# A change to a kernel

A Trainium2 kernel in raw Bass for eight cores. Each change is traced through the code before it is run; then its result is given, and at the end why.

## The reference

~~~python
import numpy as np
import jax
import jax.numpy as jnp
def _softmax(x, axis=-1):
    return jax.nn.softmax(x, axis=axis)
def _gelu(x):
    return jax.nn.gelu(x, approximate=True)
def _silu(x):
    return jax.nn.silu(x)
def _sigmoid(x):
    return jax.nn.sigmoid(x)
def _layernorm(x, axis=-1, eps=1e-5):
    m = jnp.mean(x, axis=axis, keepdims=True)
    v = jnp.var(x, axis=axis, keepdims=True)
    return (x - m) / jnp.sqrt(v + eps)
def _scatter_add(tgt, idx, src, axis=0):
    return tgt.at[idx].add(src)
def _segment_sum(src, seg, n):
    return jax.ops.segment_sum(src, seg, n)
kernel_name = 'mk_seq_preln_d1_jaxref_2048_9ac964'
def setup_inputs(seed: int = 0):
    np.random.seed(seed)
    _w = jnp.asarray
    def _L0_attn_setup():
        import jax, jax.numpy as jnp
        import numpy as np
        D_MODEL = 2048
        N_HEADS = 16
        N_KV_HEADS = 4
        HEAD_DIM = D_MODEL // N_HEADS
        ROPE_BASE = 10000.0
        def _rope_tables(T, head_dim):
            half = head_dim // 2
            theta = 1.0 / ROPE_BASE ** (jnp.arange(half, dtype=jnp.float32) / half)
            m = jnp.arange(T, dtype=jnp.float32)
            freqs = jnp.outer(m, theta)
            return (jnp.cos(freqs), jnp.sin(freqs))
        def _apply_rope(x, cos, sin):
            half = x.shape[-1] // 2
            x1, x2 = (x[..., :half], x[..., half:])
            cos = cos[None, None, :, :]
            sin = sin[None, None, :, :]
            return jnp.concatenate([x1 * cos - x2 * sin, x1 * sin + x2 * cos], axis=-1)
        key = jax.random.key(seed)
        ks = jax.random.split(key, 5)
        B, T = (4, 2048)
        x = jax.random.normal(ks[0], (B, T, D_MODEL), dtype=jnp.float32)
        Wq = jax.random.normal(ks[1], (D_MODEL, N_HEADS * HEAD_DIM), dtype=jnp.float32) * 0.02
        Wk = jax.random.normal(ks[2], (D_MODEL, N_KV_HEADS * HEAD_DIM), dtype=jnp.float32) * 0.02
        Wv = jax.random.normal(ks[3], (D_MODEL, N_KV_HEADS * HEAD_DIM), dtype=jnp.float32) * 0.02
        Wo = jax.random.normal(ks[4], (N_HEADS * HEAD_DIM, D_MODEL), dtype=jnp.float32) * (0.02 / np.sqrt(2.0))
        return {'x': x, 'Wq': Wq, 'Wk': Wk, 'Wv': Wv, 'Wo': Wo}
    _L0_attn_in = _L0_attn_setup()
    def _L0_ffn_setup():
        import jax, jax.numpy as jnp
        import numpy as np
        TOP_K = 8
        NEG_INF = -1000000000.0
        key = jax.random.key(seed)
        ks = jax.random.split(key, 6)
        B, S, H, I, E, G, GS = (1, 2048, 2048, 1408, 64, 8, 8)
        sc = 0.02
        return {'hidden_states': jax.random.normal(ks[0], (B, S, H), jnp.float32), 'gate_w': jax.random.normal(ks[1], (E, H), jnp.float32) * sc, 'mask_up_w': jax.random.normal(ks[2], (G, H, GS), jnp.float32) * sc, 'gate_proj_w': jax.random.normal(ks[3], (G, I, H), jnp.float32) * sc, 'up_proj_w': jax.random.normal(ks[4], (G, I, H), jnp.float32) * sc, 'down_proj_w': jax.random.normal(ks[5], (G, H, I), jnp.float32) * sc, 'inv_map': jnp.arange(G * GS, dtype=jnp.int64).reshape(G, GS)}
    _L0_ffn_in = _L0_ffn_setup()
    _d = {
        "L0_attn_x": _L0_attn_in["x"],
        "L0_attn_Wq": _L0_attn_in["Wq"],
        "L0_attn_Wk": _L0_attn_in["Wk"],
        "L0_attn_Wv": _L0_attn_in["Wv"],
        "L0_attn_Wo": _L0_attn_in["Wo"],
        "L0_ffn_gate_w": _L0_ffn_in["gate_w"],
        "L0_ffn_mask_up_w": _L0_ffn_in["mask_up_w"],
        "L0_ffn_gate_proj_w": _L0_ffn_in["gate_proj_w"],
        "L0_ffn_up_proj_w": _L0_ffn_in["up_proj_w"],
        "L0_ffn_down_proj_w": _L0_ffn_in["down_proj_w"],
        "L0_ffn_inv_map": _L0_ffn_in["inv_map"],
    }
    _x0 = _d["L0_attn_x"]
    _d["L0_attn_x"] = jax.random.normal(jax.random.fold_in(jax.random.key(seed), 1), (4, 2048, 2048), dtype=_x0.dtype)
    del _x0
    return _d
def reference(L0_attn_x, L0_attn_Wq, L0_attn_Wk, L0_attn_Wv, L0_attn_Wo, L0_ffn_gate_w, L0_ffn_mask_up_w, L0_ffn_gate_proj_w, L0_ffn_up_proj_w, L0_ffn_down_proj_w, L0_ffn_inv_map):
    def _L0_attn_ref(x, Wq, Wk, Wv, Wo):
        import jax, jax.numpy as jnp
        import numpy as np
        D_MODEL = 2048
        N_HEADS = 16
        N_KV_HEADS = 4
        HEAD_DIM = D_MODEL // N_HEADS
        ROPE_BASE = 10000.0
        def _rope_tables(T, head_dim):
            half = head_dim // 2
            theta = 1.0 / ROPE_BASE ** (jnp.arange(half, dtype=jnp.float32) / half)
            m = jnp.arange(T, dtype=jnp.float32)
            freqs = jnp.outer(m, theta)
            return (jnp.cos(freqs), jnp.sin(freqs))
        def _apply_rope(x, cos, sin):
            half = x.shape[-1] // 2
            x1, x2 = (x[..., :half], x[..., half:])
            cos = cos[None, None, :, :]
            sin = sin[None, None, :, :]
            return jnp.concatenate([x1 * cos - x2 * sin, x1 * sin + x2 * cos], axis=-1)
        B, T, C = x.shape
        groups = N_HEADS // N_KV_HEADS
        q = (x @ Wq).reshape(B, T, N_HEADS, HEAD_DIM).transpose(0, 2, 1, 3)
        k = (x @ Wk).reshape(B, T, N_KV_HEADS, HEAD_DIM).transpose(0, 2, 1, 3)
        v = (x @ Wv).reshape(B, T, N_KV_HEADS, HEAD_DIM).transpose(0, 2, 1, 3)
        cos, sin = _rope_tables(T, HEAD_DIM)
        q = _apply_rope(q, cos, sin)
        k = _apply_rope(k, cos, sin)
        k = jnp.repeat(k, groups, axis=1)
        v = jnp.repeat(v, groups, axis=1)
        scale = 1.0 / np.sqrt(HEAD_DIM)
        scores = jnp.einsum('bhqd,bhkd->bhqk', q, k) * scale
        pos = jnp.arange(T)
        dist = jnp.minimum(pos[None, :] - pos[:, None], 0).astype(jnp.float32)
        slopes = 2.0 ** (-8.0 * jnp.arange(1, N_HEADS + 1, dtype=jnp.float32) / N_HEADS)
        alibi = slopes[:, None, None] * dist[None, :, :]
        scores = scores + alibi[None]
        causal = pos[None, :] > pos[:, None]
        scores = jnp.where(causal[None, None], -jnp.inf, scores)
        weights = jax.nn.softmax(scores, axis=-1)
        out = jnp.einsum('bhqk,bhkd->bhqd', weights, v)
        out = out.transpose(0, 2, 1, 3).reshape(B, T, N_HEADS * HEAD_DIM)
        return out @ Wo
    def _L0_ffn_ref(hidden_states, gate_w, mask_up_w, gate_proj_w, up_proj_w, down_proj_w, inv_map):
        import jax, jax.numpy as jnp
        import numpy as np
        TOP_K = 8
        NEG_INF = -1000000000.0
        B, S, H = hidden_states.shape
        x = hidden_states.reshape(-1, H)
        N = x.shape[0]
        E = gate_w.shape[0]
        scores = jax.nn.softmax(x @ gate_w.T, axis=-1)
        topk_w, topk_idx = jax.lax.top_k(scores, TOP_K)
        w_e = jnp.zeros((N, E), x.dtype).at[jnp.arange(N)[:, None], topk_idx].add(topk_w)
        flat = w_e[:, inv_map]
        scalar = flat.sum(-1)
        soft = jax.nn.softmax(jnp.where(flat == 0, NEG_INF, flat), axis=-1)
        xg = x[:, None, :] + jnp.einsum('ngi,ghi->ngh', soft, mask_up_w)
        g = jnp.einsum('ngh,gih->ngi', xg, gate_proj_w)
        u = jnp.einsum('ngh,gih->ngi', xg, up_proj_w)
        a = jax.nn.silu(g) * u
        d = jnp.einsum('ngi,ghi->ngh', a, down_proj_w)
        y = jnp.einsum('ng,ngh->nh', scalar, d)
        return y.reshape(B, S, H)
    x = L0_attn_x
    x = x + _L0_attn_ref(_layernorm(x, axis=-1), L0_attn_Wq, L0_attn_Wk, L0_attn_Wv, L0_attn_Wo)
    x = x + _L0_ffn_ref(_layernorm(x, axis=-1), L0_ffn_gate_w, L0_ffn_mask_up_w, L0_ffn_gate_proj_w, L0_ffn_up_proj_w, L0_ffn_down_proj_w, L0_ffn_inv_map)
    return x
~~~

## The kernel

This version passes the check below. Parts that the changes do not touch are left out, as marked.

~~~python
import numpy as np
import ml_dtypes
import concourse.bass as bass
import concourse.mybir as mybir
from concourse.bass_utils import run_bass_kernel_spmd
try:
    from concourse import compiler_utils as _cu
    _flags = _cu.get_compiler_flags()
    _nf = [f.replace("--enable-ldw-opt=false", "--enable-ldw-opt=true")
           for f in _flags]
    if _nf != _flags:
        _cu.set_compiler_flags(_nf)
except Exception:
    pass
F32 = mybir.dt.float32
# ... lines 16 to 19 left out
AX = mybir.AxisListType
BF = ml_dtypes.bfloat16
B, T, D = 4, 2048, 2048
NH, NKV, HD = 16, 4, 128
# ... lines 24 to 29 stand in the diff
HEADS = [15, 5, 14, 4, 13, 3, 12, 2, 11, 1, 10, 6, 9, 7, 8, 0]
def _key_tiles(h):
    n_own = sum(1 for d in range(8) if _SLOPES[h] * max(256 * d - 127, 0) < 150.0)
    n_oth = sum(1 for d in range(8) if _SLOPES[h] * (256 * d + 1) < 150.0)
    out = []
    for d in range(0, 8, 2):
        for kb, n in ((0, n_own), (8, n_oth)):
# ... lines 37 to 39 left out
            elif n - d == 1:
# ... lines 41 to 45 left out
def _f32(a):
    return np.ascontiguousarray(a, dtype=np.float32)
def stage_host(inputs):
    x = np.asarray(inputs["L0_attn_x"], dtype=np.float32)
    gate_w = _f32(inputs["L0_ffn_gate_w"])
    mask_up = _f32(inputs["L0_ffn_mask_up_w"])
    inv_map = np.asarray(inputs["L0_ffn_inv_map"]).astype(np.int32)
    muta = np.ascontiguousarray(mask_up.transpose(0, 2, 1).reshape(G * GS, D))
    gmask = np.zeros((4, 32, 8), np.float32)
# ... lines 55 to 63 stand in the diff
        "Wk": _f32(_f32(inputs["L0_attn_Wk"]).reshape(16, 128, 4, 128).transpose(2, 1, 0, 3)),
        "Wv": _f32(_f32(inputs["L0_attn_Wv"]).reshape(2, 8, 128, 512).transpose(0, 2, 1, 3)),
        "Wo": _f32(_f32(inputs["L0_attn_Wo"]).reshape(16, 128, 4, 512).transpose(2, 1, 0, 3)),
        "gate_w": gate_w,
        "mutaT": muta,
        "wgu": wgu, "wdn": wdn,
        "inv_flat": inv_map.reshape(1, E),
        "IDN_F32": np.eye(128, dtype=np.float32),
        "ones_row": np.ones((1, 64), np.float32),
        "iota64": np.arange(64, dtype=np.float32).reshape(64, 1),
        "Sg8": gmask,
    }
    slopes = 2.0 ** (-8.0 * np.arange(1, NH + 1, dtype=np.float32) / NH)
    kpos = np.arange(128, dtype=np.float32) - 63.5
    alibi = np.zeros((128, NH, 2, 8), np.float32)
# ... lines 79 to 113 left out
AV_FIRST = {}
# ... lines 115 to 121 left out
    until, at = [], 8.0
    for t in range(NT):
        rates = [(need - at) / (m - t + 1) for m, need in marks if m >= t]
        at = min(at + max(rates + [0.0]), 8.0 * min(TILES[t][0] + NQT, NH))
        until.append(int(at + 0.999))
    return until
Q_UNTIL = _q_parts_until()
def _ot_after():
    after, nxt = {}, 0
    for t in range(NT + 2):
        parts = Q_UNTIL[min(t, NT - 1)]
        if nxt < NH and t >= T0[nxt + 1] + 3 and parts % 4 == 0:
            after[t] = nxt
            nxt += 1
    return after, nxt
# ... lines 137 to 139 left out
def build():
    nc = bass.Bass("TRN2", target_bir_lowering=False)
    dr = {}
    def din(name, shape, dtype):
        dr[name] = nc.dram_tensor(name, list(shape), dtype, kind="ExternalInput").ap()
    din("x_perm", (T, D), F32)
    din("Wq", (16, 128, 16, 128), F32)
# ... lines 147 to 153 stand in the diff
    din("Sg8", (128, 8), F32)
# ... lines 155 to 160 stand in the diff
    ARF = AR.ap().bitcast(F32)
    def bfv(off_b, n):
        assert off_b % 2 == 0
        return ARB[:, off_b // 2: off_b // 2 + n]
    def f32v(off_b, n):
        assert off_b % 4 == 0
        return ARF[:, off_b // 4: off_b // 4 + n]
    XLN = bfv(0, 16 * 2048)
    PSB = [bfv(65536 + 2048 * k, 1024) for k in range(4)]
    QT = [bfv(73728 + 2048 * k, 1024) for k in range(NQT)]
    COS2K = f32v(81920, 2048); SIN2K = f32v(90112, 2048)
    OT = bfv(98304, 16 * 1024)
    KT = bfv(147456, 4 * 2048)
    VA = bfv(163840, 16 * 4 * 130).rearrange("p (tt kv f) -> p tt kv f", kv=4, f=130)
# ... lines 175 to 178 left out
    WK = bfv(65536, 4 * 2048).rearrange("p (kv hh f) -> p kv hh f", hh=16, f=128)
    QCOS = f32v(180480, 512); QSIN = f32v(182528, 512)
    ON = [bfv(184576 + 2048 * k, 1024).rearrange("p (j f) -> p j f", f=128) for k in range(2)]
# ... lines 182 to 184 left out
    XLN2 = bfv(65536, 16 * 1024).rearrange("p (hh t) -> p hh t", t=1024)
    WO = [bfv(131072 + 16384 * k, 16 * 512).rearrange("p (dh n) -> p dh n", n=512) for k in range(2)]
    XT = f32v(163840, 2048).rearrange("p (hh t) -> p hh t", t=128)
# ... lines 188 to 195 left out
    SOFT4 = f32v(176896, 256)
    MX = f32v(175104, 64)
    RST = f32v(175360, 128)
    XNF = f32v(180224, 2048)
# ... lines 200 to 207 stand in the diff
    def cst(nbytes):
        nonlocal co
        o = co
# ... lines 211 to 213 left out
    SOFTT = bfv(alibi_off, 2048).rearrange("p (u t) -> p u t", t=1024)
    ALIBI = f32v(alibi_off, 256)
    TRI = bfv(alibi_off + 1024, 128)
    IDNB = bfv(alibi_off + 1280, 128)
# ... lines 218 to 220 left out
    SOFTG = bfv(softg_off, 1024)
# ... lines 222 to 233 left out
    PS = [nc.alloc_psum_tensor(f"PS{k}", [128, 1024], F32).ap() for k in range(4)]
# ... lines 235 to 246 left out
    x_c = dr["x_perm"].rearrange("(tt p) (dc n) -> tt dc p n", p=128, n=512)
    o_r = out.rearrange("(tt p) d -> tt p d", p=128)
    BANK = [PS[k // 2][:, (k % 2) * 512:(k % 2) * 512 + 512] for k in range(8)]
    SETA = (PS[0], PS[1])
    SETB = (PS[2], PS[3])
    XBANK = [PS[0].bitcast(BF16)[:, 1024 * k:1024 * k + 1024] for k in range(2)]
    QBANK = BANK[7]
    QBANK_BF = PS[3].bitcast(BF16)[:, 1024:2048]
    def sem(name):
        return nc.alloc_semaphore(name)
    const_ld = sem("const_ld"); inv_ld = sem("inv_ld")
    gw_ld = sem("gw_ld"); muta_ld = sem("muta_ld")
    x_ld = [sem(f"x_ld{k}") for k in range(4)]
    xb_ld = [sem(f"xb_ld{k}") for k in range(4)]
    wv_ld = sem("wv_ld"); wk_ld = [sem(f"wk_ld{k}") for k in range(4)]
# ... lines 262 to 268 stand in the diff
    ln_ln = sem("ln_ln"); ln_rstd = sem("ln_rstd"); ln_nmr = sem("ln_nmr")
    x_normed = sem("x_normed"); x_tposed = sem("x_tposed"); xln_done = sem("xln_done")
    v_mm = sem("v_mm"); v_done = sem("v_done"); v_ones = sem("v_ones"); v_ready = sem("v_ready")
    k_mm = sem("k_mm"); k_raw = sem("k_raw")
    k_cos = sem("k_cos"); k_sin = sem("k_sin"); k_done = sem("k_done")
    q_mm = sem("q_mm"); q_raw = sem("q_raw")
    q_cos = sem("q_cos"); q_sin = sem("q_sin"); q_done = sem("q_done")
    sc_done = sem("sc_done"); p_exp = sem("p_exp"); av_done = sem("av_done")
    o_recip = sem("o_recip"); o_norm = sem("o_norm"); o_tposed = sem("o_tposed"); ot_done = sem("ot_done")
    inv_mm = sem("inv_mm"); pid_done = sem("pid_done")
    gw_mm = sem("gw_mm"); gw_done = sem("gw_done")
    wo_mm = sem("wo_mm"); x1_add = sem("x1_add"); x1_st = sem("x1_st"); x1_mv = sem("x1_mv")
    ln2_ln = sem("ln2_ln"); ln2_rstd = sem("ln2_rstd"); ln2_nmr = sem("ln2_nmr")
    xn_done = sem("xn_done"); xn_tposed = sem("xn_tposed"); xt_done = sem("xt_done")
    xln2_done = sem("xln2_done")
    lg_mm = sem("lg_mm"); lgt_done = sem("lgt_done"); lg_tposed = sem("lg_tposed"); lg_done = sem("lg_done")
    rt_max = sem("rt_max"); rt_neg = sem("rt_neg")
    rt_sum = sem("rt_sum"); rt_exp = sem("rt_exp"); rt_wu = sem("rt_wu"); rt_rs = sem("rt_rs")
    rt_ws = sem("rt_ws"); ws_done = sem("ws_done"); rt_e2 = sem("rt_e2"); rt_n2 = sem("rt_n2")
    rt_den = sem("rt_den"); soft_done = sem("soft_done"); soft_tposed = sem("soft_tposed")
    softt_done = sem("softt_done")
# ... lines 290 to 295 stand in the diff
              (IOTA64[0:64, :], dr["iota64"]),
              (SG8, dr["Sg8"])]
    NCONST = 16 * len(CONSTS)
    def sync_program(sy):
        sy.dma_start(out=IDNB, in_=dr["IDN_BF"]).then_inc(id_ld, 16)
        for tt in range(16):
            if tt >= 4:
                sy.wait_ge(x_normed, tt - 3)
            sy.dma_start(out=XL[tt % 4], in_=x_r[tt]).then_inc(x_ld[tt % 4], 16)
            if tt == 3:
                for dst, src in CONSTS:
                    sy.dma_start(out=dst, in_=src).then_inc(const_ld, 16)
            if tt % 3 == 1 and tt >= 4:
                c = tt // 3 - 1
                cols = slice(512 * c, 512 * c + 512)
                sy.dma_start(out=COS2K[:, cols], in_=dr["COS2_K"][:, cols]).then_inc(tab_ld[c], 16)
                sy.dma_start(out=SIN2K[:, cols], in_=dr["SIN2_K"][:, cols]).then_inc(tab_ld[c], 16)
        sy.wait_ge(o_norm, 3 * NH)
        sy.dma_start(out=GWRAW[0:64, :], in_=dr["gate_w"]).then_inc(gw_ld, 16)
        sy.wait_ge(o_tposed, NH)
        for w in range(32):
            dc, tt = w // 8, w % 8
# ... lines 318 to 323 stand in the diff
            sy.dma_start(out=o_r[tt][:, hc * 512:(hc + 1) * 512],
                         in_=X1[:, tt, hc * 512:(hc + 1) * 512]).then_inc(out_st, 16)
        sy.wait_ge(out_st, 32 * 16)
    def gpsimd_program(gp):
        gp.wait_ge(x_ld[2], 16)
        for k in range(2):
            gp.dma_start(out=WV[k], in_=dr["Wv"][k]).then_inc(wv_ld, 16)
        for kv in range(4):
            if kv == 0:
                gp.wait_ge(wv_ld, 32)
            else:
                gp.wait_ge(x_ld[kv - 1], 32)
            gp.dma_start(out=WK[:, kv, :, :], in_=dr["Wk"][kv]).then_inc(wk_ld[kv], 16)
        gp.dma_start(out=INVF[0:1, 0:64], in_=dr["inv_flat"]).then_inc(inv_ld, 16)
        gp.wait_ge(x_ld[3], 48)
        for i in range(NH):
            if i == 1:
                gp.wait_ge(v_mm, 16)
            elif i >= 2:
                gp.wait_ge(q_mm, 2 * (i - 1))
            gp.dma_start(out=WSL[i % 2].rearrange("p (hh q) -> p hh q", q=128),
                         in_=dr["Wq"][HEADS[i]]).then_inc(wq_ld[i % 2], 16)
        for dc in range(4):
            if dc == 1:
                gp.wait_ge(sc_done, NT)
# ... lines 349 to 356 stand in the diff
            for r in range(4):
# ... lines 358 to 382 stand in the diff
                    gp.wait_ge(down_mm, 8 * (m + 1))
                    fetch_down(m + 2)
    def tensor_program(te):
        te.wait_ge(id_ld, 16)
        def x_transpose(tt):
            te.wait_ge(x_normed, tt + 1)
            for half in range(2):
# ... lines 390 to 392 left out
                for j in range(8):
                    hh = 8 * half + j
                    ins = nc.tensor.transpose(XBANK[half][:, j * 128:(j + 1) * 128],
                                              XN[tt % 2][:, hh * 128:(hh + 1) * 128], IDNB)
                ins.then_inc(x_tposed, 1)
        def v_tile(tt):
# ... lines 399 to 403 left out
            for hh in range(16):
                ins = nc.tensor.matmul(BANK[2 + tt % 2], XLN[:, hh * 2048 + tt * 128:hh * 2048 + tt * 128 + 128],
                                       WV[hh // 8][:, hh % 8, :], start=(hh == 0), stop=(hh == 15))
            ins.then_inc(v_mm, 1)
        def k_unit(u):
# ... lines 409 to 414 left out
            for hh in range(16):
                ins = nc.tensor.matmul(BANK[4 + u % 3], WK[:, kv, hh, :],
                                       XLN[:, hh * 2048 + c * 512:hh * 2048 + c * 512 + 512],
                                       start=(hh == 0), stop=(hh == 15))
            ins.then_inc(k_mm, 1)
        def q_part(k):
# ... lines 421 to 426 left out
            for hh in range(4 * part, 4 * part + 4):
                ins = nc.tensor.matmul(
# ... lines 429 to 433 left out
        def scores(t):
# ... lines 435 to 447 left out
            for m in range(m0, m1):
# ... lines 449 to 452 left out
                ins = nc.tensor.matmul(sc[:, at:at + n], KT[:, key:key + 128],
# ... lines 454 to 456 left out
        def weighted_values(t):
# ... lines 458 to 461 left out
            for dd in range(nd):
# ... lines 463 to 465 left out
                for m in _keys_at(tile, dd):
                    j = m + d + dd
                    first = (t, dd, m) == AV_FIRST[i, j // 3]
# ... lines 469 to 471 left out
                    ins = nc.tensor.matmul(BANK[4 + j // 3][:, (j % 3) * 129:(j % 3) * 129 + 129],
# ... lines 473 to 475 left out
        def turn_output(i):
# ... lines 477 to 481 left out
            for j in range(8):
                ins = nc.tensor.transpose(QBANK_BF[:, j * 128:(j + 1) * 128], ON[i % 2][:, j, :], IDNB)
# ... lines 484 to 496 left out
        for t in range(NT + 2):
            if t < NT:
                scores(t)
                parts = range(Q_UNTIL[t - 1] if t else 8, Q_UNTIL[t])
                first = next((k for k in parts if k % 4 == 0), Q_UNTIL[t])
# ... lines 502 to 515 left out
        def gate_w_turned():
# ... lines 517 to 520 left out
            for hh in range(16):
                if hh >= 8 and hh % 4 == 0:
                    te.wait_ge(gw_done, hh // 4 - 1)
                ins = nc.tensor.matmul(BANK[3 + (hh // 4) % 2][:, (hh % 4) * 128:(hh % 4) * 128 + 128],
# ... lines 525 to 528 left out
        def wo_tile(w):
# ... lines 530 to 536 left out
            for dh in range(16):
                ins = nc.tensor.matmul(BANK[w % 3], OT[:, dh * 1024 + tt * 128:dh * 1024 + tt * 128 + 128],
                                       WO[dc % 2][:, dh, :], start=(dh == 0), stop=(dh == 15))
            ins.then_inc(wo_mm, 1)
        def xn_transpose(tt):
            te.wait_ge(xn_done, tt + 1)
            for q in range(4):
# ... lines 544 to 548 left out
                for j in range(4):
                    hh = 4 * q + j
                    ins = nc.tensor.transpose(BANK[3 + q % 2][:, j * 128:(j + 1) * 128],
                                              XNF[:, hh * 128:(hh + 1) * 128], IDNF)
                ins.then_inc(xn_tposed, 1)
        def router(tt):
# ... lines 555 to 557 left out
            for hh in range(16):
                ins = nc.tensor.matmul(BANK[5][:, 0:128], GWT2[:, hh, :], XT[:, hh, :],
                                       start=(hh == 0), stop=(hh == 15))
            ins.then_inc(lg_mm, 1)
        def router_transpose(tt):
# ... lines 563 to 565 left out
            nc.tensor.transpose(BANK[6][:, 0:128], LGT, IDNF).then_inc(lg_tposed, 1)
        def soft_transpose(tt):
            te.wait_ge(soft_done, 2 * tt + 2)
            if tt >= 1:
                te.wait_ge(softt_done, tt)
            for u in range(2):
                ins = nc.tensor.matmul(BANK[7][:, u * 128:u * 128 + 128],
                                       SOFT4[:, 128 * u:128 * u + 128], IDNF, is_transpose=True, start=(u == 0), stop=True, skip_group_check=True)
            ins.then_inc(soft_tposed, 1)
# ... lines 575 to 578 left out
        for tt in range(8):
# ... lines 580 to 596 left out
        def xg_pair(g, p):
            n = g * 8 + p
            if p == 0:
                te.wait_ge(softg_done, g + 1)
                if g % 4 == 0:
                    te.wait_ge(muta_ld, 64 * (g // 4 + 1))
# ... lines 603 to 637 stand in the diff
                for tt in range(8):
                    t = 32 * g + 8 * hc + tt
                    k = 8 * hc + tt
                    if k >= 4:
# ... lines 642 to 656 stand in the diff
        def x_stats(tt):
            ve.wait_ge(x_ld[tt % 4], 16 * (tt // 4 + 1))
            if tt >= 8:
                ve.wait_ge(x_mv, tt - 7)
# ... lines 661 to 670 left out
            ve.tensor_scalar(out=nmean1(tt), in0=mv1(tt, 0), scalar1=-1.0, scalar2=None,
                             op0=ALU.mult).then_inc(x_neg, 1)
        def k_rope(u):
            c, kv = u // 4, u % 4
            raw = RAW[:, (u % 2) * 512:(u % 2) * 512 + 512]
            cols = slice(c * 512, c * 512 + 512)
# ... lines 677 to 680 left out
            ve.tensor_copy(out=raw, in_=BANK[4 + u % 3]).then_inc(k_raw, 1)
# ... lines 682 to 684 left out
            ve.tensor_tensor(out=QCOS, in0=raw, in1=COS2K[:, cols], op=ALU.mult).then_inc(k_cos, 1)
            ve.tensor_tensor(out=QSIN[0:64, :], in0=raw[64:128, :], in1=SIN2K[64:128, cols],
                             op=ALU.mult).then_inc(k_sin, 1)
            ve.tensor_tensor(out=QSIN[64:128, :], in0=raw[0:64, :], in1=SIN2K[0:64, cols],
                             op=ALU.mult).then_inc(k_sin, 1)
            ve.wait_ge(k_cos, u + 1)
            ve.wait_ge(k_sin, 2 * u + 2)
            ve.tensor_tensor(out=KT[:, kv * 2048 + c * 512:kv * 2048 + c * 512 + 512], in0=QCOS, in1=QSIN,
                             op=ALU.add).then_inc(k_done, 1)
# ... lines 694 to 705 left out
        ve.tensor_scalar(out=VA[:, 8, :, :], in0=VA[:, 8, :, :], scalar1=OTH0, scalar2=None,
                         op0=ALU.mult).then_inc(v_ready, 1)
# ... lines 708 to 717 left out
        def q_rope(n):
            i, c = n // 2, n % 2
            cols = slice(c * 512, c * 512 + 512)
# ... lines 721 to 766 left out
        ve.tensor_copy(out=PID[0:64, 0:64], in_=IDNF[0:64, 0:64]).then_inc(pid_done, 1)
# ... lines 768 to 864 left out
        for tt in range(8):
# ... lines 866 to 890 left out
        def softg(g):
            if g >= 1:
                ve.wait_ge(xg_mm, g * 8)
            else:
                ve.wait_ge(softt_done, 8)
            ve.tensor_scalar(out=SOFTG, in0=SOFTT[:, g // 4, :], scalar1=SG8[:, g:g + 1],
                             scalar2=None, op0=ALU.mult).then_inc(softg_done, 1)
        def xg_pair(g, p):
# ... lines 899 to 919 stand in the diff
                for tt in range(8):
                    k = 8 * hc + tt
                    t = 32 * g + k
                    dst = X1[:, tt, hc * 512:(hc + 1) * 512]
                    ve.wait_ge(down_mm, t + 1)
                    if g >= 1:
# ... lines 926 to 933 stand in the diff
            if tt >= 4:
                se.wait_ge(x_normed, tt - 3)
                se.wait_ge(ln_nmr, tt - 3)
# ... lines 937 to 953 left out
        def v_evict(tt):
            se.wait_ge(v_mm, tt + 1)
            se.copy(out=VA[:, tt, :, 0:128],
                    in_=BANK[2 + tt % 2].rearrange("p (kv f) -> p kv f", f=128)).then_inc(v_done, 1)
# ... lines 958 to 998 left out
        for q in range(4):
            se.wait_ge(gw_mm, q + 1)
            se.copy(out=GWT2[:, 4 * q:4 * q + 4, :],
                    in_=BANK[3 + q % 2].rearrange("p (a b) -> p a b", b=128)).then_inc(gw_done, 1)
# ... lines 1003 to 1012 left out
        def xln2(tt):
            se.wait_ge(xt_done, 4 * tt + 4)
            se.copy(out=XLN2[:, :, tt * 128:(tt + 1) * 128], in_=XT).then_inc(xln2_done, 1)
# ... lines 1016 to 1030 left out
        for tt in range(8):
# ... lines 1032 to 1034 left out
            if tt >= 2:
                router_exp(tt - 2)
                router_exp2(tt - 2)
        xln2(7)
# ... lines 1039 to 1052 stand in the diff
            sync_program(sy)
        @blk.gpsimd
        def _(gp):
            gpsimd_program(gp)
        @blk.tensor
        def _(te):
            tensor_program(te)
        @blk.vector
        def _(ve):
            vector_program(ve)
        @blk.scalar
        def _(se):
# ... lines 1065 to 1082 left out
~~~

## The check

Each version is built for the chip and then run in the instruction-level simulator with its race detector on. The run must end, and the outputs must be finite and agree with the reference within bounds. A version can fail by a data race, a semaphore race, a deadlock, NaN or inf, wrong values, a read of memory that it has not written, or a refusal by the build. The simulator fills memory that was never written with NaN and refuses most reads of bytes that still belong to an earlier tile. The race detector takes semaphore waits and drains, with what follows from them, as order. Queue order serves between TensorE's matmuls and transposes, except in the row-tile case below; on another engine it does not order a compute instruction's write after an earlier compute instruction's read, whatever the distance. It also counts as data races, when nothing orders them, two engines on one PSUM bank and 32-partition quadrant, reads included; two matmuls from different row tiles of one tiling mode into one bank and quadrant; and two Pool instructions in which different Q7 cores both read or both write the same 16 partitions, the cores being counted from each operand's start partition. A wait on an engine's compute instruction covers its earlier compute instructions. Most reads of SBUF or PSUM bytes last written under another tensor's name are refused, padding included.

## Change 1, to the kernel above

~~~diff
--- before.py
+++ after.py
@@ -24,6 +24,7 @@
 G, I, E, GS = 8, 1408, 64, 8
 NI = 11
 OWN, TOWN = 8, 1024
+NCL = 2
 C_SCALE = float(1.0 / np.sqrt(128.0))
 EPS = 1e-5
 _SLOPES = 2.0 ** (-8.0 * np.arange(1, NH + 1) / NH)
@@ -55,9 +56,12 @@
     for g in range(8):
         gmask[:, (g % 4) * 8:(g % 4 + 1) * 8, g] = 1.0
     gmask = gmask.reshape(128, 8)
-    wgu = np.empty((G, NI, 128, 2, 16, 128), np.float32)
+    wgu = np.empty((G, NI, 2, 128, 2, 8, 128), np.float32)
     for k, name in enumerate(("L0_ffn_gate_proj_w", "L0_ffn_up_proj_w")):
-        wgu[:, :, :, k] = _f32(inputs[name]).reshape(G, NI, 128, 16, 128).transpose(0, 1, 4, 3, 2)
+        w = _f32(inputs[name]).reshape(G, NI, 128, 2, 8, 128).transpose(0, 1, 5, 3, 4, 2)
+        for kh in range(2):
+            wgu[:, :, kh if k == 0 else 1 - kh, :, k] = w[:, :, :, kh]
+    wgu = wgu.reshape(G, NI, 2, 128, 2, 1024)
     wdn = _f32(_f32(inputs["L0_ffn_down_proj_w"]).reshape(G, 4, 512, NI, 128).transpose(0, 1, 4, 3, 2))
     shared = {
         "Wq": _f32(_f32(inputs["L0_attn_Wq"]).reshape(16, 128, 16, 128).transpose(2, 1, 0, 3)),
@@ -147,7 +151,7 @@
     din("Wk", (4, 128, 16, 128), F32); din("Wv", (2, 128, 8, 512), F32)
     din("Wo", (4, 128, 16, 512), F32)
     din("gate_w", (E, D), F32); din("mutaT", (64, D), F32)
-    din("wgu", (G, NI, 128, 2, 16, 128), F32); din("wdn", (G, 4, 128, NI, 512), F32)
+    din("wgu", (G, NI, 2, 128, 2, 1024), F32); din("wdn", (G, 4, 128, NI, 512), F32)
     din("inv_flat", (1, E), I32)
     din("IDN_F32", (128, 128), F32)
     din("ones_row", (1, 64), F32); din("iota64", (64, 1), F32)
@@ -155,6 +159,7 @@
     din("COS2_K", (128, T), F32); din("SIN2_K", (128, T), F32)
     din("alibi", (128, 256), F32); din("tri_neg", (128, 128), BF16)
     din("IDN_BF", (128, 128), BF16); din("oth0_valid", (128, 1), F32)
+    xs = nc.dram_tensor("xs", [16, 128, TOWN], BF16, kind="Internal").ap()
     out = nc.dram_tensor("out", [TOWN, D], F32, kind="ExternalOutput").ap()
     AR = nc.alloc_sbuf_tensor("AR", [128, 212352], mybir.dt.uint8)
     ARB = AR.ap().bitcast(BF16)
@@ -200,8 +205,16 @@
     XB = [f32v(188416 + 2048 * k, 512) for k in range(4)]
     GWT2 = f32v(196608, 2048).rearrange("p (hh e) -> p hh e", e=128)
     XG = bfv(98304, 16 * 1024)
-    APR = bfv(131072, NI * 1024)
-    GU = [bfv(153600 + 8192 * k, 4096).rearrange("p (w hh q) -> p w hh q", w=2, q=128) for k in range(3)]
+    XGB = XG.rearrange("p (hh tc n) -> p hh tc n", tc=2, n=512)
+    B11, B12, B21, B22 = XGB[:, 0:8, 0], XGB[:, 0:8, 1], XGB[:, 8:16, 0], XGB[:, 8:16, 1]
+    EB = [bfv(131072 + 8192 * k, 4096).rearrange("p (hh n) -> p hh n", n=512) for k in range(3)]
+    APR = bfv(65536, NI * 1024)
+    TM1, TM5, TW, TV = (f32v(88064 + 2048 * k, 512) for k in range(4))
+    XR = [bfv(88064 + 2048 * k, 1024) for k in range(4)]
+    GU = [bfv(155648 + 8192 * k, 4096).rearrange("p (hf b f) -> p hf b f", hf=2, b=2) for k in range(2)]
+    A11, A22 = [GU[k][:, 0, 0] for k in range(2)], [GU[k][:, 0, 1] for k in range(2)]
+    A12, A21 = [GU[k][:, 1, 0] for k in range(2)], [GU[k][:, 1, 1] for k in range(2)]
+    SP, SQ, SR = (bfv(172032 + 2048 * k, 1024) for k in range(3))
     DN = [bfv(178176 + 11264 * k, NI * 512).rearrange("p (it n) -> p it n", n=512) for k in range(2)]
     MUTA = bfv(200704, 2048)
     co = 204800
@@ -262,7 +275,8 @@
     id_ld = sem("id_ld"); tab_ld = [sem(f"tab_ld{k}") for k in range(4)]
     wq_ld = [sem("wq_ld0"), sem("wq_ld1")]
     wo_ld = [sem("wo_ld0"), sem("wo_ld1")]
-    gu_ld = [sem(f"gu_ld{k}") for k in range(3)]
+    gu_ld = [[sem(f"gu_ld{k}_{h}") for h in range(2)] for k in range(2)]
+    xs_st = sem("xs_st"); xr_ld = [sem(f"xr_ld{k}") for k in range(4)]
     dn_ld = [sem("dn_ld0"), sem("dn_ld1")]
     out_st = sem("out_st")
     x_stat = sem("x_stat"); x_mv = sem("x_mv"); x_neg = sem("x_neg")
@@ -290,6 +304,13 @@
     softg_done = sem("softg_done"); xg_mm = sem("xg_mm"); xg_done = sem("xg_done")
     gu_mm = sem("gu_mm"); sil_done = sem("sil_done"); apr_done = sem("apr_done")
     down_mm = sem("down_mm"); y_add = sem("y_add")
+    e_sum = sem("e_sum"); b21_dif = sem("b21_dif"); b12_dif = sem("b12_dif")
+    sp_sum = sem("sp_sum"); sq_sum = sem("sq_sum"); sr_sum = sem("sr_sum")
+    a12_dif = sem("a12_dif"); a21_dif = sem("a21_dif")
+    st_mm = sem("st_mm"); m5_out = sem("m5_out"); m1_out = sem("m1_out")
+    w_dif = sem("w_dif"); v_sum = sem("v_sum"); c11_sum = sem("c11_sum"); c22_sum = sem("c22_sum")
+    def apr_after(n):
+        return n + 1 if n < NCL else NCL + 2 * (n + 1 - NCL)
     CONSTS = [(OTH0, dr["oth0_valid"]), (IDNF, dr["IDN_F32"]),
               (ONESROW[0:1, :], dr["ones_row"]),
               (ALIBI, dr["alibi"]), (TRI, dr["tri_neg"]),
@@ -318,6 +339,18 @@
             if w >= 4:
                 sy.wait_ge(x1_add, w - 3)
             sy.dma_start(out=XB[w % 4], in_=x_c[tt, dc]).then_inc(xb_ld[w % 4], 16)
+        for tt in range(8):
+            sy.wait_ge(xln2_done, tt + 1)
+            sy.dma_start(out=xs.rearrange("hh p t -> p hh t")[:, :, tt * 128:(tt + 1) * 128],
+                         in_=XLN2[:, :, tt * 128:(tt + 1) * 128]).then_inc(xs_st, 16)
+        sy.wait_ge(xs_st, 16 * 8)
+        for g in range(1, G):
+            for j in range(16):
+                if j == 0:
+                    sy.wait_ge(apr_done, apr_after(g * NI - 1))
+                elif j >= 4:
+                    sy.wait_ge(xg_done, 16 * g + j - 3)
+                sy.dma_start(out=XR[j % 4], in_=xs[j // 2 + 8 * (j % 2)]).then_inc(xr_ld[j % 4], 16)
         for m in range(32):
             hc, tt = m // 8, m % 8
             sy.wait_ge(y_add, (G - 1) * 32 + m + 1)
@@ -349,8 +382,8 @@
             elif dc >= 2:
                 gp.wait_ge(wo_mm, 8 * (dc - 1))
             gp.dma_start(out=WO[dc % 2], in_=dr["Wo"][dc]).then_inc(wo_ld[dc % 2], 16)
-        def fetch_gate_up(n):
-            gp.dma_start(out=GU[n % 3], in_=dr["wgu"][n // NI, n % NI]).then_inc(gu_ld[n % 3], 16)
+        def fetch_gate_up(n, h):
+            gp.dma_start(out=GU[n % 2][:, h], in_=dr["wgu"][n // NI, n % NI, h]).then_inc(gu_ld[n % 2][h], 16)
         def fetch_down(m):
             gp.dma_start(out=DN[m % 2], in_=dr["wdn"][m // 4, m % 4]).then_inc(dn_ld[m % 2], 16)
         def fetch_mask_up(half):
@@ -358,25 +391,31 @@
                 gp.dma_start(out=MUTA[32 * r:32 * r + 32, :],
                              in_=dr["mutaT"][32 * half:32 * half + 32, :]).then_inc(muta_ld, 16)
         gp.wait_ge(wo_mm, 32)
-        fetch_gate_up(0)
+        for h in range(2):
+            fetch_gate_up(0, h)
         gp.wait_ge(lg_mm, 8)
         gp.wait_ge(xln2_done, 8)
         fetch_mask_up(0)
-        fetch_gate_up(1)
+        for h in range(2):
+            fetch_gate_up(1, h)
         fetch_down(0)
         fetch_down(1)
-        gp.wait_ge(softt_done, 8)
-        gp.wait_ge(ws_done, 8)
-        fetch_gate_up(2)
         for g in range(G):
             for i in range(NI):
                 n = g * NI + i
                 if n == 3 * NI:
                     gp.wait_ge(xg_mm, 32)
                     fetch_mask_up(1)
-                if n + 3 < G * NI:
+                if n < NCL:
                     gp.wait_ge(gu_mm, n + 1)
-                    fetch_gate_up(n + 3)
+                    for h in range(2):
+                        fetch_gate_up(n + 2, h)
+                elif n + 2 < G * NI:
+                    gp.wait_ge(a21_dif, n - NCL + 1)
+                    gp.wait_ge(st_mm, 7 * (n - NCL) + 4)
+                    fetch_gate_up(n + 2, 0)
+                    gp.wait_ge(st_mm, 7 * (n - NCL) + 7)
+                    fetch_gate_up(n + 2, 1)
             for hc in range(4):
                 m = 4 * g + hc
                 if m + 2 < 4 * G:
@@ -603,35 +642,71 @@
             if n >= 1:
                 te.wait_ge(xg_done, 2 * n)
             for r in range(4):
-                hh, tc = 2 * p + r // 2, r % 2
+                hh, tc = p + 8 * (r // 2), r % 2
                 ins = nc.tensor.matmul(BANK[r + 4 if g == 0 else r], MUTA[32 * r:32 * r + 32, hh * 128:(hh + 1) * 128],
                                        SOFTG[32 * r:32 * r + 32, tc * 512:(tc + 1) * 512], start=True, stop=True)
             ins.then_inc(xg_mm, 1)
+        def plain_tile(n):
+            psG, psU = SETA if n % 2 == 0 else SETB
+            k = n % 2
+            for j, hh in enumerate([q // 2 + 8 * (q % 2) for q in range(16)]):
+                if n == 0 and j % 2 == 0:
+                    if j < 14:
+                        xg_pair(0, j // 2 + 1)
+                    else:
+                        te.wait_ge(xg_done, 16)
+                cols = slice((hh % 8) * 128, (hh % 8) * 128 + 128)
+                for ps, w in ((psG, (A11 if hh < 8 else A12)[k]), (psU, (A21 if hh < 8 else A22)[k])):
+                    for tc in range(2):
+                        ins = nc.tensor.matmul(ps[:, tc * 512:(tc + 1) * 512], w[:, cols], XGB[:, hh, tc],
+                                               start=(j == 0), stop=(j == 15))
+            ins.then_inc(gu_mm, 1)
+        def product(bank, w, x, first, need=None):
+            for hh in range(8):
+                if need is not None and hh % 2 == 0:
+                    te.wait_ge(need, hh // 2 + 1)
+                ins = nc.tensor.matmul(bank, w[:, hh * 128:(hh + 1) * 128], x[:, hh, :],
+                                       start=(first and hh == 0), stop=(hh == 7), skip_group_check=True)
+            ins.then_inc(st_mm, 1)
+        def seven_products(n):
+            u, k = n - NCL, n % 2
+            a, b, c, d = BANK[4 * (n % NI % 2):4 * (n % NI % 2) + 4]
+            te.wait_ge(sp_sum, u + 1)
+            product(c, SP, B22, True)
+            product(b, A22[k], B21, True, b21_dif if u == 0 else None)
+            te.wait_ge(sq_sum, u + 1)
+            if u == 0:
+                te.wait_ge(e_sum, 12)
+            product(a, SQ, EB[0], True)
+            te.wait_ge(m5_out, u + 1)
+            product(c, A11[k], B12, False, b12_dif if u == 0 else None)
+            te.wait_ge(sr_sum, u + 1)
+            te.wait_ge(w_dif, u + 1)
+            product(b, SR, B11, False)
+            te.wait_ge(a12_dif, u + 1)
+            te.wait_ge(m1_out, u + 1)
+            product(a, A12[k], EB[2], False)
+            te.wait_ge(a21_dif, u + 1)
+            product(d, A21[k], EB[1], True)
         xg_pair(0, 0)
         for g in range(G):
             for i in range(NI):
                 n = g * NI + i
-                psG, psU = SETA if i % 2 == 0 else SETB
-                te.wait_ge(gu_ld[n % 3], 16 * (n // 3 + 1))
+                for h in range(2):
+                    te.wait_ge(gu_ld[n % 2][h], 16 * (n // 2 + 1))
                 if i >= 2:
-                    te.wait_ge(apr_done, n - 1)
+                    te.wait_ge(apr_done, apr_after(n - 2))
                 elif i == 0 and g >= 1:
                     te.wait_ge(xg_done, 16 * (g + 1))
+                    te.wait_ge(e_sum, 12 * (g + 1))
+                    te.wait_ge(b21_dif, 4 * (g + 1))
+                    te.wait_ge(b12_dif, 4 * (g + 1))
                 elif i == 1 and g >= 1:
                     te.wait_ge(y_add, 32 * g)
-                for hh in range(16):
-                    if n == 0 and hh % 2 == 0:
-                        if hh < 14:
-                            xg_pair(0, hh // 2 + 1)
-                        else:
-                            te.wait_ge(xg_done, 16)
-                    for w, ps in ((0, psG), (1, psU)):
-                        for tc in range(2):
-                            ins = nc.tensor.matmul(
-                                ps[:, tc * 512:(tc + 1) * 512], GU[n % 3][:, w, hh, :],
-                                XG[:, hh * 1024 + tc * 512: hh * 1024 + tc * 512 + 512],
-                                start=(hh == 0), stop=(hh == 15))
-                ins.then_inc(gu_mm, 1)
+                if n < NCL:
+                    plain_tile(n)
+                else:
+                    seven_products(n)
             for hc in range(4):
                 m = 4 * g + hc
                 te.wait_ge(dn_ld[m % 2], 16 * (m // 2 + 1))
@@ -642,15 +717,15 @@
                         te.wait_ge(y_add, t - 3)
                     for it in range(NI):
                         if k == 0 and it == 0:
-                            te.wait_ge(apr_done, g * NI + NI - 1)
+                            te.wait_ge(apr_done, apr_after(g * NI + NI - 2))
                         elif k == 0 and it == NI - 1:
-                            te.wait_ge(apr_done, g * NI + NI)
+                            te.wait_ge(apr_done, apr_after(g * NI + NI - 1))
                         ins = nc.tensor.matmul(
                             BANK[4 + k % 4], APR[:, it * 1024 + tt * 128: it * 1024 + tt * 128 + 128],
                             DN[m % 2][:, it, :], start=(it == 0), stop=(it == NI - 1))
                     ins.then_inc(down_mm, 1)
-                    if g + 1 < G and k % 4 == 0:
-                        xg_pair(g + 1, k // 4)
+                    if g + 1 < G and k % 3 == 2 and k < 24:
+                        xg_pair(g + 1, k // 3)
     def vector_program(ve):
         ve.memset(scr(62), EPS)
         ve.memset(VA[:, :, :, 128:130], 1.0).then_inc(v_ones, 1)
@@ -899,21 +974,113 @@
             ve.wait_ge(xg_mm, g * 8 + p + 1)
             if g == 0 and p == 0:
                 ve.wait_ge(xln2_done, 8)
-            for hh in (2 * p, 2 * p + 1):
-                ve.tensor_tensor(out=XG[:, hh * 1024:(hh + 1) * 1024], in0=(SETA if g else SETB)[hh % 2], in1=XLN2[:, hh, :],
-                                 op=ALU.add).then_inc(xg_done, 1)
+            for r in range(2):
+                hh, j = p + 8 * r, 2 * p + r
+                if g >= 1:
+                    ve.wait_ge(xr_ld[j % 4], 16 * (4 * (g - 1) + j // 4 + 1))
+                ve.tensor_tensor(out=XG[:, hh * 1024:(hh + 1) * 1024], in0=(SETA if g else SETB)[r],
+                                 in1=XR[j % 4] if g else XLN2[:, hh, :], op=ALU.add).then_inc(xg_done, 1)
+        def token_sum(g, q, k):
+            x0, x1 = ((B11, B22), (B11, B12), (B21, B22))[k]
+            hs = slice(2 * q, 2 * q + 2)
+            ve.wait_ge(xg_done, 16 * g + 4 * q + 4)
+            ve.tensor_tensor(out=EB[k][:, hs], in0=x0[:, hs], in1=x1[:, hs], op=ALU.add).then_inc(e_sum, 1)
+        def b21_less_b11(g, q):
+            hs = slice(2 * q, 2 * q + 2)
+            ve.wait_ge(e_sum, 12 * g + 3 * q + 3)
+            ve.tensor_tensor(out=B21[:, hs], in0=B21[:, hs], in1=B11[:, hs], op=ALU.subtract).then_inc(b21_dif, 1)
+        def b12_less_b22(g, q):
+            hs = slice(2 * q, 2 * q + 2)
+            ve.wait_ge(e_sum, 12 * g + 3 * q + 3)
+            ve.tensor_tensor(out=B12[:, hs], in0=B12[:, hs], in1=B22[:, hs], op=ALU.subtract).then_inc(b12_dif, 1)
+        def weights_landed(n):
+            for h in range(2):
+                ve.wait_ge(gu_ld[n % 2][h], 16 * (n // 2 + 1))
+        def sum_p(n):
+            u = n - NCL
+            weights_landed(n)
+            if u >= 1:
+                ve.wait_ge(st_mm, 7 * (u - 1) + 1)
+            ve.tensor_tensor(out=SP, in0=A11[n % 2], in1=A12[n % 2], op=ALU.add).then_inc(sp_sum, 1)
+        def sum_q(n):
+            u = n - NCL
+            if u >= 1:
+                ve.wait_ge(st_mm, 7 * (u - 1) + 3)
+            ve.tensor_tensor(out=SQ, in0=A11[n % 2], in1=A22[n % 2], op=ALU.add).then_inc(sq_sum, 1)
+        def sum_r(n):
+            u = n - NCL
+            if u >= 1:
+                ve.wait_ge(st_mm, 7 * (u - 1) + 5)
+            ve.tensor_tensor(out=SR, in0=A21[n % 2], in1=A22[n % 2], op=ALU.add).then_inc(sr_sum, 1)
+        def a12_less_a22(n):
+            ve.wait_ge(sp_sum, n - NCL + 1)
+            ve.tensor_tensor(out=A12[n % 2], in0=A12[n % 2], in1=A22[n % 2], op=ALU.subtract).then_inc(a12_dif, 1)
+        def a21_less_a11(n):
+            ve.wait_ge(sr_sum, n - NCL + 1)
+            ve.tensor_tensor(out=A21[n % 2], in0=A21[n % 2], in1=A11[n % 2], op=ALU.subtract).then_inc(a21_dif, 1)
+        def plain_up(n):
+            cols = slice(n * 1024, (n + 1) * 1024)
+            ve.wait_ge(sil_done, n + 1)
+            ve.tensor_tensor(out=APR[:, cols], in0=(SETA if n % 2 == 0 else SETB)[1], in1=APR[:, cols],
+                             op=ALU.mult).then_inc(apr_done, 1)
+        def gate_up_tile(n):
+            u, i = n - NCL, n % NI
+            a, b, c, d = BANK[4 * (i % 2):4 * (i % 2) + 4]
+            nxt = n + 1 < G * NI
+            sum_r(n)
+            a21_less_a11(n)
+            ve.wait_ge(st_mm, 7 * u + 2)
+            ve.wait_ge(m5_out, u + 1)
+            ve.tensor_tensor(out=TW, in0=b, in1=TM5, op=ALU.subtract).then_inc(w_dif, 1)
+            ve.wait_ge(w_dif, u + 1)
+            ve.wait_ge(m1_out, u + 1)
+            if u >= 1:
+                ve.wait_ge(apr_done, apr_after(n - 1))
+            ve.tensor_tensor(out=TV, in0=TM1, in1=TW, op=ALU.add).then_inc(v_sum, 1)
+            if nxt:
+                sum_p(n + 1)
+            ve.wait_ge(st_mm, 7 * u + 4)
+            ve.wait_ge(v_sum, 3 * u + 1)
+            ve.tensor_tensor(out=TV, in0=c, in1=TV, op=ALU.add).then_inc(v_sum, 1)
+            if nxt:
+                sum_q(n + 1)
+            ve.wait_ge(st_mm, 7 * u + 5)
+            ve.wait_ge(v_sum, 3 * u + 2)
+            ve.tensor_tensor(out=TV, in0=TV, in1=b, op=ALU.subtract).then_inc(v_sum, 1)
+            if nxt:
+                a12_less_a22(n + 1)
+            ve.wait_ge(st_mm, 7 * u + 6)
+            ve.tensor_tensor(out=TW, in0=a, in1=TW, op=ALU.add).then_inc(c11_sum, 1)
+            t1, t2 = slice(i * 1024, i * 1024 + 512), slice(i * 1024 + 512, (i + 1) * 1024)
+            ve.wait_ge(sil_done, NCL + 2 * u + 2)
+            ve.tensor_tensor(out=APR[:, t1], in0=b, in1=APR[:, t1], op=ALU.mult).then_inc(apr_done, 1)
+            ve.wait_ge(st_mm, 7 * u + 7)
+            ve.wait_ge(v_sum, 3 * u + 3)
+            ve.tensor_tensor(out=TV, in0=d, in1=TV, op=ALU.add).then_inc(c22_sum, 1)
+            ve.wait_ge(c22_sum, u + 1)
+            ve.tensor_tensor(out=APR[:, t2], in0=TV, in1=APR[:, t2], op=ALU.mult).then_inc(apr_done, 1)
         softg(0)
         for p in range(8):
             xg_pair(0, p)
+        for q in range(4):
+            for k in range(3):
+                token_sum(0, q, k)
+        plain_up(0)
+        sum_p(NCL)
+        sum_q(NCL)
+        a12_less_a22(NCL)
+        ve.wait_ge(gu_mm, NCL)
+        for q in range(4):
+            b21_less_b11(0, q)
+        plain_up(1)
+        for q in range(4):
+            b12_less_b22(0, q)
         ve.wait_ge(ws_done, 8)
         for g in range(G):
             for i in range(NI):
                 n = g * NI + i
-                psU = (SETA if i % 2 == 0 else SETB)[1]
-                cols = slice(i * 1024, (i + 1) * 1024)
-                ve.wait_ge(sil_done, n + 1)
-                ve.tensor_tensor(out=APR[:, cols], in0=psU, in1=APR[:, cols],
-                                 op=ALU.mult).then_inc(apr_done, 1)
+                if n >= NCL:
+                    gate_up_tile(n)
                 if i == 5 and g + 1 < G:
                     softg(g + 1)
             for hc in range(4):
@@ -926,8 +1093,17 @@
                         ve.wait_ge(y_add, t - 31)
                     ve.scalar_tensor_tensor(out=dst, in0=BANK[4 + k % 4], scalar=WS[:, 8 * tt + g:8 * tt + g + 1],
                                             in1=dst, op0=ALU.mult, op1=ALU.add).then_inc(y_add, 1)
-                    if g + 1 < G and k % 4 == 0:
-                        xg_pair(g + 1, k // 4)
+                    if g + 1 < G:
+                        if k % 3 == 2 and k < 24:
+                            xg_pair(g + 1, k // 3)
+                        q = (k - 6) // 6
+                        if k >= 6 and k % 6 == 0 and q < 4:
+                            token_sum(g + 1, q, 0)
+                            token_sum(g + 1, q, 1)
+                            token_sum(g + 1, q, 2)
+                        if k >= 6 and k % 6 == 1 and q < 4:
+                            b21_less_b11(g + 1, q)
+                            b12_less_b22(g + 1, q)
     def scalar_program(se):
         def x_rstd(tt):
             se.wait_ge(x_mv, tt + 1)
@@ -1039,14 +1215,27 @@
         for tt in (6, 7):
             router_exp(tt)
             router_exp2(tt)
-        for n in range(G * NI):
-            i = n % NI
-            psG = (SETA if i % 2 == 0 else SETB)[0]
-            cols = slice(i * 1024, (i + 1) * 1024)
+        se.wait_ge(xs_st, 16 * 8)
+        for n in range(NCL):
             se.wait_ge(gu_mm, n + 1)
-            if n >= NI and i == 0:
-                se.wait_ge(down_mm, 32 * (n // NI))
-            se.activation(APR[:, cols], psG, AF.Silu).then_inc(sil_done, 1)
+            se.activation(APR[:, n * 1024:(n + 1) * 1024], (SETA if n % 2 == 0 else SETB)[0], AF.Silu).then_inc(sil_done, 1)
+        for n in range(NCL, G * NI):
+            g, i, u = n // NI, n % NI, n - NCL
+            a, b, c, d = BANK[4 * (i % 2):4 * (i % 2) + 4]
+            se.wait_ge(st_mm, 7 * u + 1)
+            if u >= 1:
+                se.wait_ge(w_dif, u)
+            se.copy(out=TM5, in_=c).then_inc(m5_out, 1)
+            se.wait_ge(st_mm, 7 * u + 3)
+            if u >= 1:
+                se.wait_ge(v_sum, 3 * u - 2)
+            se.copy(out=TM1, in_=a).then_inc(m1_out, 1)
+            if g >= 1 and i == 0:
+                se.wait_ge(down_mm, 32 * g)
+            se.wait_ge(v_sum, 3 * u + 2)
+            se.activation(APR[:, i * 1024 + 512:(i + 1) * 1024], c, AF.Silu).then_inc(sil_done, 1)
+            se.wait_ge(c11_sum, u + 1)
+            se.activation(APR[:, i * 1024:i * 1024 + 512], TW, AF.Silu).then_inc(sil_done, 1)
     with nc.Block() as blk:
         @blk.sync
         def _(sy):
~~~

### Trace

1. The hunks in order.
 - Constant `NCL = 2`.
 - Host `wgu` becomes (G, NI, 2, 128, 2, 1024).
 - `din("wgu")` follows it, and a DRAM scratch `xs` is added.
 - The SBUF map gains XGB/B11..B22, EB, TM1/TM5/TW/TV, XR and SP/SQ/SR. APR moves to 65536, and GU becomes two buffers of two halves.
 - New semaphores and `apr_after`.
 - Sync: XLN2 is stored to `xs`, and XR is loaded from it.
 - Gpsimd: half fetches under new waits; the `softt_done`/`ws_done` waits go.
 - Tensor: plain tiles 0 and 1, then seven products per tile; the xg pairs are respaced.
 - Vector: block sums, recombination, XR as xg input.
 - Scalar: TM5/TM1 copies and two Silus per tile.

2. Host layout. Slot `kh if k == 0 else 1 - kh`: half 0 holds gate kh=0 (A11) and up kh=1 (A22); half 1 holds gate kh=1 (A12) and up kh=0 (A21). `GU[k][:, hf, b]` reads exactly that. The transpose (0,1,5,3,4,2) gives (G,NI,p,kh,8,i), and the DMA shapes are [128,2,1024] on both sides. The f32-to-bf16 cast is issued from gpsimd, as the Trainium skill's DMA page requires.

3. Is the algebra right? Write M5=(A11+A12)B22, M4=A22(B21-B11), M1=(A11+A22)(B11+B22), M3=A11(B12-B22), M2=(A21+A22)B11, M7=(A12-A22)(B21+B22), M6=(A21-A11)(B11+B12).
 - Bank c = M5+M3 = C12. Bank b = M4+M2 = C21. Bank a = M1+M7. Bank d = M6.
 - TW = M4-M5, then a+TW = C11.
 - TV = M1+M4-M5, plus c gives M1+M4+M3, minus b gives M1+M3-M2, plus d gives C22.
 - APR t1 is C21 times silu(C11); t2 is C22 times silu(C12). All four agree with Strassen.

4. Accumulation across pauses. `start=(first and hh == 0)`: the resumed product leaves the bits of its bank set, and the other groups' starts lie in other banks, so it adds. The Trainium skill's PSUM page allows a synchronised read inside a group. The reads are fenced: PE waits `m5_out` before resuming c, `w_dif` before b, `m1_out` before a.

5. Bytes. XG ends at 131072. EB takes 131072 to 155648, GU to 172032, SP/SQ/SR to 178176, then DN. APR takes 65536 to 88064, TM/XR to 96256, all inside XLN2 (to 98304). No two live new buffers overlap except XR with TM, which is intended.

6. APR and TM over XLN2. Scalar waits `xs_st, 16 * 8` before the first Silu, so the stores have read XLN2. Vector's reads end at `xg_done` 16, which PE waits at j=14 of tile 0 before `gu_mm` 1. The first vector writes there follow `sil_done` or `m5_out`. Eight stores share `xs_st`, but both waits ask for the full 128. This closes.

7. SP/SQ/SR lie over SOFT4 (176896), MX (175104) and RST (175360), while `ve.wait_ge(ws_done, 8)` stands after `sum_q`. Can SQ overwrite live router data? `plain_up(0)` first waits `sil_done` 1. That is scalar after all its router work, and through `gu_mm` 1 and `xg_done` 16 it covers every vector router instruction before it. PE's SOFT4 reads are covered by `softt_done` 8 in `softg(0)`. The left-out router lines therefore do not decide this. GU[1] (163840 to 172032) is exactly XT, and its fetch waits `lg_mm` 8 and `xln2_done` 8. GU[0] lies inside WO[1], after `wo_mm` 32.

8. Start. Plain order 0,8,1,9,...: at j=0 `xg_pair(0,1)` waits `xg_done` 2, so hh 0 and 8 exist; at j=12 pair 7 waits 14; at j=14 the wait is 16. Tile 1 needs unmodified B21 and B12; vector waits `gu_mm` 2 before `b21_less_b11`, and the EB sums only read XG. Tile 2's B21 and B12 products use `need` counts 1..4, and EB waits `e_sum` 12.

9. Weight buffers. Tile 2 uses GU[0], refetched after `gu_mm` 1; vector and PE wait 32. For n=2 (u=0), half 0 is refetched after `a21_dif` 1 and `st_mm` 4, past the A22 product (2), the A11 product (4) and vector's SP, SQ, A12, SR and A21 operations, all issued earlier. Half 1 waits `st_mm` 7, past A12 and A21. Last: n=85 fetches 87. Each half has its own semaphore, and only one fetch per half is in flight.

10. Vector temporaries. SP of n+1 waits 7u+1, SQ 7u+3, SR 7u+5, each its last reader. In-place A12 waits `sp_sum`, A21 waits `sr_sum`. TM5 is rewritten after `w_dif` u, TM1 after `v_sum` 3u-2. TV is rewritten after `apr_after(n-1)`. TW's Silu was awaited by `sil_done` before the prior t1 multiply, and `c22_sum` covers vector's own earlier TW reads. Every vector instruction has at most one PSUM input.

11. Bank sharing between scalar and vector. Silu of c waits `v_sum` 3u+2, set by vector's read of c. Vector reads a only after `st_mm` 7u+6, hence after `m1_out`. Tile n on PE waits `apr_after(n-2)`; apr_after(2)=4 includes both halves and both Silus. Down tiles wait for tile 9 before banks 4 to 7 are used, and for tile 10 before any new pair touches banks 0 to 3.

12. Cycle? Inside tile n vector waits in `sum_p(n+1)` for weights whose fetch needs only tile n-1's seven products. At i=10, the next group's first weights were fetched at i=9; its second at i=10, before the gpsimd down loop. Scalar's c Silu needs `v_sum` 3u+2, then the TW Silu needs `c11_sum`, both issued by vector before its `sil_done` wait. Nothing circles.

13. Group turn, g=1. XR loads wait `apr_after(10)` = 20, that is all of tile 10 with its TM uses. j=4 waits `xg_done` 17, the read of j=0. The vector wait for j=15 is 16*(0+3+1)=64. Pairs fall at k=2,5,...,23; token sums at 6,12,18,24 need pairs 1,3,5,7, done at 5,11,17,23; differences follow at 7,13,19,25. PE's i=0 waits 32 on `xg_done`, 24 on `e_sum`, 8 on each difference, so TM writes follow XR reads. PE's pair at k=5 waits vector's pair at k=2, which needs only `down_mm` up to that point.

14. Precision: block sums are rounded to bf16 before the products, which enlarges the FFN error by a small factor. The bounds are not printed, so some doubt stays here. About 21 semaphores are added, and the printed total stays under the 256 on the core, of which some are reserved.

15. Forecast: no access was found unordered. The riskiest is SQ written over RST/MX before the `ws_done` wait, closed by `ve.wait_ge(sil_done, n + 1)` in `plain_up(0)`. The remaining risk is numerical or in left-out lines. A pass is expected.

Verdict before the run: it passes the check (chance of passing: 80 in 100).

### Result

The version passed the check. It also gave the right result on a Trainium2 chip.

## Why change 1 passed

A near version gave wrong values:

~~~text
output 0 (4, 2048, 2048): relative error 1.073e-01 (under 2e-2 is asked for); farthest at (0, 36, 1704): 0.013685464859008789 for 2.43491268157959
~~~

From that version to this one:

~~~diff
--- before.py
+++ after.py
@@ -60,6 +60,6 @@
     for k, name in enumerate(("L0_ffn_gate_proj_w", "L0_ffn_up_proj_w")):
         w = _f32(inputs[name]).reshape(G, NI, 128, 2, 8, 128).transpose(0, 1, 5, 3, 4, 2)
-        wgu[:, :, k, :, 0] = w[:, :, :, k]
-        wgu[:, :, 1 - k, :, 1] = w[:, :, :, 1 - k]
+        for kh in range(2):
+            wgu[:, :, kh if k == 0 else 1 - kh, :, k] = w[:, :, :, kh]
     wgu = wgu.reshape(G, NI, 2, 128, 2, 1024)
     wdn = _f32(_f32(inputs["L0_ffn_down_proj_w"]).reshape(G, 4, 512, NI, 128).transpose(0, 1, 4, 3, 2))
~~~

The near version broke in the host packing. Device code takes fixed slots: `A11, A22` are `GU[k][:, 0, 0]` and `GU[k][:, 0, 1]`, and `A12, A21` are `GU[k][:, 1, 0]` and `GU[k][:, 1, 1]`. So half 0 must hold gate columns kh=0 and up columns kh=1, and half 1 must hold gate kh=1 and up kh=0. `wgu[:, :, kh if k == 0 else 1 - kh, :, k] = w[:, :, :, kh]` writes exactly that.

The near version stored by `[k, :, 0]` and `[1 - k, :, 1]`. Gate went to half 0 block 0 (kh=0, correct) and half 1 block 1 (kh=1). Up went to half 1 block 0 (kh=1) and half 0 block 1 (kh=0). Thus the A12 slot held A22, the A22 slot held A21 and the A21 slot held A12.

Every element of `np.empty` was still filled and every shape and wait was unchanged, so the run ended finite, with relative error 1.073e-01. `plain_tile` and `seven_products` both consume the mixed blocks. The rule comes from the code: the packing must match the views. The packing lines are the only difference between the two runs.

The trace in hindsight. The forecast was right. Step 2 decided it: it matched each written slot with `GU[k][:, hf, b]`, and those are the lines in which the near version differs. Step 3 then tied the blocks to the correct products.

Recounted: `apr_after(10)` is 20, the XR wait for j=15 is 64, 21 semaphores are added, and SR ends at 178176, where DN starts. No step that the forecast rests on is false. One phrase of step 13 is too narrow: vector's pair at k=2 needs more than `down_mm`, since `xg_pair` there also waits `xg_mm` and `xr_ld`. The first is PE's own earlier pair and the second needs only loads released by `apr_done` 20, so no circle arises.

Step 14 left the bf16 block sums open; the pass settles that they stay within the bound, and the chip's right result agrees. Step 7 leaned on router lines partly left out, and the pass shows no fault there.

To carry over. When a change regroups weights on the host for a block algorithm, write out for every matrix and half which slot it lands in, and compare each slot with the device view that names that block; a permutation stays finite and fully written.
